# Layer-normalised multi-head attention followed by a top-two expert MLP

A Trainium2 kernel in raw Bass, and a series of changes to it. Each change is traced through the code, then its result is given.

Eight batches of 512 tokens are normalised, projected and stored in DRAM as high and low parts, which sp loads back as stacked Q and K strips. Tensor works through 16 groups per batch: score matmuls go to scalar through the rotating bX banks, while score maxima, attention sums and projections go to vector through the two bD buffers in one counted order, with s_d for filled and s_dd for taken. After batch 3 and four groups of batch 4, the experts run on rows that gpsimd scattered into slot_x, and their results go to slot_y. Gpsimd gathers those results back, and a combine adds the weighted rows to acc, which sp writes out. All ordering between engines is by explicit semaphores.

## The inputs

The reference program's inputs, by name, type and shape:

~~~text
L0_attn_x: float32 [8, 512, 128]
L0_attn_wq_w: float32 [128, 128]
L0_attn_wq_b: float32 [128]
L0_attn_wk_w: float32 [128, 128]
L0_attn_wk_b: float32 [128]
L0_attn_wv_w: float32 [128, 128]
L0_attn_wv_b: float32 [128]
L0_attn_wo_w: float32 [128, 128]
L0_attn_wo_b: float32 [128]
L0_ffn_gate_w: float32 [128, 8]
L0_ffn_c_fc: float32 [8, 128, 512]
L0_ffn_fc_bias: float32 [8, 1, 512]
L0_ffn_c_proj: float32 [8, 512, 128]
L0_ffn_proj_bias: float32 [8, 1, 128]
~~~

## The kernel

This version passes the check below. Parts that the changes do not touch are left out, as marked.

~~~python
from contextlib import ExitStack
import concourse.bass as bass
from concourse import mybir
from concourse.alu_op_type import AluOpType as ALU
F32 = mybir.dt.float32
F32R = mybir.dt.float32r
I32 = mybir.dt.int32
ACT = mybir.ActivationFunctionType
AX = mybir.AxisListType
P = 128
B, T, C = 8, 512, 128
H, DH = 16, 8
E, TOPK = 8, 2
HID = 4 * C
N = B * T
CAP = int(1.25 * N * TOPK / E)
SLOTS = E * CAP
NT = N // P
TT = T // P
HC = HID // P
ST = CAP // P
SCALE = float(DH) ** -0.5
EPS = 1e-5
MASKED = -float(2 ** 100)
UH = 8
UNITS = H // UH
GROUPS = 2 * TT
GB = UNITS * GROUPS
LEAD = 8
HALVES = 2 * UNITS
QUAD = 4
STRIP = P // QUAD
ROW_MASK = 3 * DH
ROW_MAX = ROW_MASK + 1
NR_MAX, NR_EXP = ROW_MASK + 1, ROW_MASK + 3
HI, LO = (1, 0), (0, 1)
BIGSLOT = 4.0 * SLOTS
CH = [(0, 512), (512, 512), (1024, 256)]
NCH = len(CH)
KN = TOPK * NT
EXPERTS_AFTER = 3
COMBINED_BY_POOL = 7
N_CONST, N_LATER = 8, 3
WR_DMAS, LOAD_DMAS, MAX_DMAS = 4, 8, 4
ZERO_DMAS = 10
D_FIRST = (LEAD + 4) * 2
D_TURN = GB * 2 + 3
D_EXPERTS_FROM = D_FIRST + EXPERTS_AFTER * D_TURN + D_TURN
GROUPS_BEFORE = (EXPERTS_AFTER + 1) * GB + 4
def taken_out(b):
    return D_FIRST + (b + 1) * D_TURN + (E * D_EXPERT if b > EXPERTS_AFTER else 0)
class Count:
    def __init__(self, since=0):
        self.count, self.since = 0, since
    def step(self, k=1):
        self.count += k
        self.since += k
    def value(self, k=0):
        return self.count + k
def x_filled(b, g):
    n = b * GB + g
    experts_before = E * HC * NCH if n >= GROUPS_BEFORE else 0
    attn_turned = (n - 2) // GB if n >= 2 else 0
    return 1 + 4 * (n + 1) + (n + 3) // 4 + attn_turned + experts_before
def maxima_taken(m):
    return x_filled(0, 4 * (m - 1)) + 1 if m else 1
BETWEEN = [("rows", 0), ("rows", 1), ("results", 0), ("rows", 2), ("results", 1), ("results", 2)]
D_EXPERT = len(BETWEEN)
def rows_item(e, c):
    return D_EXPERTS_FROM + (NCH + (e - 1) * D_EXPERT + BETWEEN.index(("rows", c)) if e else c)
def results_end(e):
    return D_EXPERTS_FROM + NCH + (e + 1) * D_EXPERT - (NCH if e == E - 1 else 0)
def build(nc, x, wq, wk, wv, gate, wo, bq, bk, bv, bo, c_fc, fcb, c_proj, pjb, ident_d, prefix_d, keys_d, tail_d, out):
    with ExitStack() as ctx:
        def sb(name, shape, dt=F32):
            return ctx.enter_context(nc.sbuf_tensor(name, shape, dt))
        def ps(name, shape=(P, 512)):
            return ctx.enter_context(nc.psum_tensor(name, list(shape), F32))
        def sem(name):
            return ctx.enter_context(nc.semaphore(name))
        q_rows = nc.dram_tensor("q_rows", [B, H, ROW_MASK, T], F32, kind="Internal").ap()
        k_rows = nc.dram_tensor("k_rows", [B, H, ROW_MAX, T], F32, kind="Internal").ap()
        slot_x = nc.dram_tensor("slot_x", [SLOTS, C], F32, kind="Internal").ap()
        slot_y = nc.dram_tensor("slot_y", [SLOTS, C], F32, kind="Internal").ap()
        ident = sb("ident", [P, P])
        prefix = sb("prefix", [P, P])
        prefix_r = sb("prefix_r", [P, P], F32R)
        ones_r = sb("ones_r", [P, P], F32R)
# ... lines 89 to 97 left out
        K = [sb(f"K{u}", [P, 2, T], F32R) for u in range(UNITS)]
        Q = [sb(f"Q{u}", [P, 2, T], F32R) for u in range(UNITS)]
# ... lines 100 to 171 left out
        s_gap = sem("s_gap")
        s_gexp = sem("s_gexp")
        s_ranks = sem("s_ranks")
        s_scan = sem("s_scan")
        s_prob = sem("s_prob")
        s_slots = sem("s_slots")
        s_put = [sem("s_put0"), sem("s_put1")]
        s_chain = sem("s_chain")
        s_load = [[sem(f"s_load{u}{q}") for q in range(2)] for u in range(UNITS)]
        s_x = sem("s_x")
        s_xd = sem("s_xd")
        s_pv = sem("s_pv")
        s_pvo = sem("s_pvo")
# ... lines 185 to 187 left out
        s_nq = [sem("s_nq0"), sem("s_nq1")]
        s_vaug = sem("s_vaug")
        s_w = [sem("s_w0"), sem("s_w1")]
        s_xe = sem("s_xe")
        s_xhi = sem("s_xhi")
        s_split = sem("s_split")
        s_zero = [sem("s_zero0"), sem("s_zero1")]
        s_slot = sem("s_slot")
        s_get = [[sem(f"s_get{b}{q}") for q in range(2)] for b in range(B)]
        s_comb_p = sem("s_comb_p")
        s_comb = sem("s_comb")
        s_out = sem("s_out")
        x_v = x.rearrange("(n p) c -> p n c", p=P)
        out_v = out.rearrange("(n p) c -> p n c", p=P)
        slot_x_v = slot_x.rearrange("(e s p) c -> e p s c", s=ST, p=P)
        slot_y_v = slot_y.rearrange("(e s p) c -> e p s c", s=ST, p=P)
        def rows(t, b, k=0, n=TT):
            return t[:, bass.ds(b * TT + k, n), :]
        def wait(eng, s, value):
            if value > 0:
                eng.wait_ge(s, value)
        def each_batch(step):
            for b in range(B):
                step(b, b % 2)
        def each_turn(turn):
            for b in range(B):
                turn(b, b == EXPERTS_AFTER, b == B - 1)
        def gathered(b, n):
            n += (b % 4) * TOPK * TT
            return xn_all[:, n, :] if b < 4 else hid_f[:, n * C:(n + 1) * C]
        block = ctx.enter_context(nc.Block())
        @block.sync
        def _(sp):
            def load_x(b):
                sp.dma_start(rows(acc, b), rows(x_v, b)).then_inc(s_xin[b], 16)
# ... lines 223 to 225 left out
            for t, src in ((wq_s, wq), (bq_s, bq), (wk_s, wk), (bk_s, bk)):
                sp.dma_start(t[:], src).then_inc(s_const, 16)
            sp.dma_start(wvg_s[:, 0:C], wv).then_inc(s_const, 16)
            sp.dma_start(wvg_s[:, C:C + E], gate).then_inc(s_const, 16)
            sp.dma_start(bv_s[:], bv.to_broadcast([P, C])).then_inc(s_const, 16)
            sp.dma_start(bo_s[:], bo.to_broadcast([P, C])).then_inc(s_const, 16)
            for b in range(2, B):
                load_x(b)
            for t, src in ((prefix, prefix_d), (keys, keys_d), (wo_s, wo)):
                sp.dma_start(t[:], src).then_inc(s_later, 16)
            def write_stacks(b, q):
                sp.wait_ge(s_lo, b * 2 + 2)
                for w, stack in ((0, q_rows), (1, k_rows)):
                    three = stack[b, :, 0:ROW_MASK, :].rearrange("h (c r) t -> h c (r t)", r=3)
                    sp.dma_start(three[:, :, 0:2 * T], parts[w, q].rearrange("p s t -> p (s t)")).then_inc(s_wr[b], 16)
                    sp.dma_start(three[:, :, 2 * T:3 * T], parts[w, q][:, HI[w], :]).then_inc(s_wr[b], 16)
            def load_quad(b, u, q):
                h0 = u * UH + QUAD * q
                if u == 0 and q == 0:
                    sp.wait_ge(s_wr[b], WR_DMAS * 16)
                    sp.wait_ge(s_wm[b % 2], b // 2 * 16 + 16)
                for h in range(QUAD):
                    for tile, stack, n in ((Q[u], q_rows, ROW_MASK), (K[u], k_rows, ROW_MAX)):
                        sp.dma_start(tile[STRIP * h:STRIP * h + n, q, :].bitcast(F32), stack[b, h0 + h]
                                     ).then_inc(s_load[u][q], 16)
            def max_rows(u, q, m):
                sp.wait_ge(s_xd, maxima_taken(m))
                for h in range(QUAD):
                    at = STRIP * h + ROW_MAX
                    sp.dma_start(Q[u][at:at + 2, q, :].bitcast(F32), nmT[q][2 * h:2 * h + 2, :].bitcast(F32)
                                 ).then_inc(s_nq[q], 16)
# ... lines 257 to 268 left out
            def load_rows(e):
                sp.dma_start(xe[:], slot_x_v[e]).then_inc(s_xe, 16)
            def load_expert(e):
                q = e % 2
                sp.dma_start(wfc[q][:], c_fc[e]).then_inc(s_w[q], 16)
                sp.dma_start(wpj[q][:], c_pj_v[e]).then_inc(s_w[q], 16)
                sp.dma_start(fcb_s[q][:], fcb[e]).then_inc(s_w[q], 16)
                sp.dma_start(pjb_s[q][:], pjb[e].to_broadcast([P, C])).then_inc(s_w[q], 16)
            def experts():
                for q in range(2):
                    sp.wait_ge(s_put[q], KN // 2 * 16)
                load_rows(0)
                sp.wait_ge(s_dd, rows_item(0, NCH - 1) + 1)
                load_rows(1)
                for e in range(E):
                    if e + 2 < E:
                        sp.wait_ge(s_dd, rows_item(e + 1, NCH - 1) + 1)
                        load_rows(e + 2)
                    sp.wait_ge(s_dd, results_end(e))
                    sp.dma_start(slot_y_v[e], ye[:]).then_inc(s_slot, 16)
                    if e + 2 < E:
                        load_expert(e + 2)
            c_pj_v = c_proj.rearrange("e (h p) c -> e p h c", p=P)
            def turn(b, with_experts, last):
                m = b * HALVES + 2
                if b == B - 2:
                    sp.wait_ge(s_x, x_filled(b, 3))
                    take_pool(0, 2)
                if last:
                    max_rows(1, 0, m)
                    max_rows(1, 1, m + 1)
                    take_pool(2, 4)
                    return
                sp.wait_ge(s_x, x_filled(b, 3))
                load_quad(b + 1, 0, 0)
                max_rows(1, 0, m)
                sp.wait_ge(s_x, x_filled(b, 7))
                load_quad(b + 1, 0, 1)
# ... lines 307 to 318 left out
            def put_out(b):
                sp.dma_start(rows(out_v, b), rows(acc, b)).then_inc(s_out, 16)
            def take_pool(start, stop):
                for b in range(start, stop):
                    sp.wait_ge(s_comb_p, b + 1)
                    put_out(b)
            each_turn(turn)
            take_pool(4, COMBINED_BY_POOL)
            for b in range(COMBINED_BY_POOL, B):
                sp.wait_ge(s_comb, b + 1 - COMBINED_BY_POOL)
                put_out(b)
            sp.wait_ge(s_out, B * 16)
        @block.gpsimd
        def _(pool):
            for tile in (*Q, *K):
                nc.gpsimd.memset(tile[:].bitcast(F32), 1.0).then_inc(s_ones, 1)
            pool.wait_ge(s_const, N_CONST * 16)
            pool.wait_ge(s_later, N_LATER * 16)
            nc.gpsimd.memset(ones_r[:].bitcast(F32), 1.0)
            nc.gpsimd.tensor_copy(prefix_r[:], prefix[:]).then_inc(s_prefix, 1)
            def front(b, q):
                pool.wait_ge(s_xn, b + 1)
                pool.wait_ge(s_xT, b + 1)
                wait(pool, s_wm[q], b // 2 * 16)
                if b > 0:
                    add_bv(b - 1)
                nc.gpsimd.tensor_scalar(mrow[q][:], xT[q][0:1, :], 0.0, MASKED, ALU.is_equal, ALU.mult).then_inc(s_mask, 1)
                pool.wait_ge(s_mask, b + 1)
                pool.dma_start(k_rows[bass.ds(b, 1), :, ROW_MASK, :], mrow[q][:, None, :].bitcast(F32).to_broadcast([1, H, T])
                               ).then_inc(s_wm[q], 16)
            def add_bv(b):
                pool.wait_ge(s_ve, b * 2 + 2)
                nc.gpsimd.tensor_tensor(rows(v_all, b), rows(v_all, b), bv_s[:, None, :].to_broadcast([P, TT, C]), ALU.add)
            each_batch(front)
            add_bv(B - 1)
            for n in range(2):
                nc.gpsimd.memset(v_aug[n][:], 0.0).then_inc(s_fill, 1)
                pool.wait_ge(s_fill, 1 + 3 * n)
                for q in range(2):
                    va = v_aug[n][:].rearrange("p j (u r) c -> p (j u) r c", u=UNITS)
                    nc.gpsimd.memset(va[:, :, 4 * q:4 * q + 4, 16 + q], 1.0).then_inc(s_fill, 1)
            steps = [0]
            def link(ins):
                ins.then_inc(s_slots, 1)
                steps[0] += 1
                pool.wait_ge(s_slots, steps[0])
            pool.wait_ge(s_ranks, 1)
            pool.wait_ge(s_scan, 1)
            flat = [t.rearrange("p n e -> p (n e)") for t in (scan[:], total[:], rank[:], hot[:].bitcast(F32))]
            link(nc.gpsimd.tensor_tensor(flat[0], flat[0], flat[1], ALU.subtract))
# ... lines 369 to 380 left out
            link(nc.gpsimd.tensor_tensor(put_f[:], put_f[:], slot_f[:], ALU.add))
            pool.wait_ge(s_prob, 1)
            nc.gpsimd.tensor_tensor(wgt[:], prob[:], keep[:], ALU.mult)
            link(nc.gpsimd.tensor_copy(put_i[:], put_f[:]))
            for b in range(B):
                pool.wait_ge(s_wr[b], WR_DMAS * 16)
            per = SLOTS * C // P // ZERO_DMAS
            nc.gpsimd.memset(hid_f[:, 0:per], 0.0).then_inc(s_fill, 1)
            pool.wait_ge(s_fill, 7)
            for h in range(ZERO_DMAS):
                pool.dma_start(slot_x.rearrange("(p h r) c -> h p (r c)", p=P, h=ZERO_DMAS)[h], hid_f[:, 0:per]
                               ).then_inc(s_zero[h % 2], 16)
                wait(pool, s_zero[1 - h % 2], (h + 1) // 2 * 16)
            pool.wait_ge(s_xn, B)
            pool.wait_ge(s_zero[(ZERO_DMAS - 1) % 2], ZERO_DMAS // 2 * 16)
            for k in range(TOPK):
                for n in range(NT):
                    col = k * NT + n
                    wait(pool, s_put[col % 2], col // 2 * 16)
                    pool.indirect_dma_start(slot_x, bass.IndirectOffsetOnAxis(ap=put_i[:, col:col + 1], axis=0),
                                            xn_all[:, n, :], None, bounds_check=SLOTS - 1, oob_is_err=False
                                            ).then_inc(s_put[col % 2], 16)
                    if col < 2 * B and col % 2 == 1:
                        b = col // 2
                        nc.gpsimd.tensor_tensor(rows(acc, b), rows(acc, b), bo_s[:, None, :].to_broadcast([P, TT, C]),
                                                ALU.add).then_inc(s_bo, 1)
            for e in range(E):
                q = e % 2
                pool.wait_ge(s_w[q], e // 2 * 64 + 64)
                wide = "p (h c) -> p h c"
                nc.gpsimd.tensor_tensor(wfc_parts[q][0][:].rearrange(wide, c=P), wfc[q][:].rearrange(wide, c=P),
                                        ones[:, None, :].to_broadcast([P, HC, P]), ALU.mult).then_inc(s_split, 1)
                pool.wait_ge(s_split, e * 2 + 1)
                nc.gpsimd.tensor_tensor(wfc_parts[q][1][:], wfc[q][:], wfc_parts[q][0][:].bitcast(F32), ALU.subtract
                                        ).then_inc(s_split, 1)
            def combine(b):
                for q in range(2):
                    pool.wait_ge(s_get[b][q], TOPK * TT // 2 * 16)
                pool.wait_ge(s_dd, taken_out(b))
                where = xn_all[:, :, :] if b < 4 else hid_f[:, 0:NT * C].rearrange("p (n c) -> p n c", c=C)
                n = b % 4 * TOPK * TT
                got = where[:, n:n + TOPK * TT, :].rearrange("p (k n) c -> p k n c", k=TOPK)
                weights = wgt[:].rearrange("p (k n) -> p k n", k=TOPK)[:, :, b * TT:(b + 1) * TT]
                for k in range(TOPK):
                    last = nc.gpsimd.tensor_tensor(got[:, k], got[:, k],
                                                   weights[:, k, :, None].to_broadcast([P, TT, C]), ALU.mult)
                link(last)
                link(nc.gpsimd.tensor_tensor(rows(acc, b), rows(acc, b), got[:, 0], ALU.add))
                nc.gpsimd.tensor_tensor(rows(acc, b), rows(acc, b), got[:, 1], ALU.add).then_inc(s_comb_p, 1)
            pool.wait_ge(s_slot, E * 16 + 16)
            for b in range(B):
                for k in range(TOPK):
                    for n in range(TT):
                        col = k * NT + b * TT + n
                        if k * TT + n >= 2:
                            pool.wait_ge(s_get[b][n % 2], (k * TT + n) // 2 * 16)
                        elif b > 0:
                            pool.wait_ge(s_get[b - 1][n % 2], TOPK * TT // 2 * 16)
                        pool.indirect_dma_start(gathered(b, k * TT + n), None, slot_y,
                                                bass.IndirectOffsetOnAxis(ap=get_i[:, col:col + 1], axis=0),
                                                bounds_check=SLOTS - 1, oob_is_err=False).then_inc(s_get[b][n % 2], 16)
                        if 0 < b <= EXPERTS_AFTER + 1 and (k, n) == (0, 2):
                            combine(b - 1)
            for b in range(EXPERTS_AFTER + 1, COMBINED_BY_POOL):
                combine(b)
        @block.scalar
        def _(act):
            def high(b, q):
                if b > 1:
                    act.wait_ge(s_wr[b - 2], WR_DMAS * 16)
                for w, bias in ((0, bq_s), (1, bk_s)):
                    act.wait_ge(s_qk, b * 2 + w + 1)
                    nc.scalar.activation(parts[w, q][:, HI[w], :].bitcast(F32R), bQK[w][:], ACT.Identity, bias=bias[:]
                                         ).then_inc(s_hi, 1)
            def values(b):
                for h in range(2):
                    act.wait_ge(s_vg, b * 2 + h + 1)
                    pv = bD[h][:, 0, 0:2 * (C + E)].rearrange("p (n c) -> p n c", n=2)
                    nc.scalar.copy(rows(v_all, b, 2 * h, 2), pv[:, :, 0:C])
                    nc.scalar.copy(rows(logit, b, 2 * h, 2), pv[:, :, C:C + E]).then_inc(s_ve, 1)
            def front(b, q):
                act.wait_ge(s_var, b + 1)
                if b == 0:
                    act.wait_ge(s_eps, 1)
                nc.scalar.activation(std[q][:], mv[q][:, :, 1], ACT.Sqrt, bias=eps[:]).then_inc(s_std, 1)
                if b > 0:
                    high(b - 1, 1 - q)
                    values(b - 1)
                act.wait_ge(s_tp, b + 1)
                wait(act, s_vg, (b - 1) * 2)
                wait(act, s_mask, b - 1)
                nc.scalar.copy(xT[q], bX[q][:]).then_inc(s_xT, 1)
            each_batch(front)
# ... lines 474 to 481 left out
            def next_x():
                act.wait_ge(s_x, x.value(1))
                return bX[x.value() % 3]
            def taken(ins):
                ins.then_inc(s_xd, 1)
                x.step()
            def maxima(m, q):
                wait(act, s_nq[q], m // 2 * (MAX_DMAS * 16))
                taken(nc.scalar.copy(nmT[q][:], next_x()[0:8, :]))
            def group(b, g, last=False, first=False):
                n = b * GB + g
                if g % 4 == 1 and not (last and g // 4 == 3):
# ... lines 494 to 506 left out
            def take_attnT():
                taken(nc.scalar.copy(attnT[:], next_x()[:]))
            def fill_v(b):
                wait(act, s_pv, (b - 1) * GB)
                if b == 0:
                    act.wait_ge(s_fill, 6)
                va = v_aug[b % 2][:].rearrange("p j (u r) c -> p (j u) r c", u=UNITS)
                vs = rows(v_all, b).rearrange("p j (u r c) -> p (j u) r c", u=UNITS, c=DH)
                for q in range(2):
                    last = nc.scalar.copy(va[:, :, 4 * q:4 * q + 4, DH * q:DH * (q + 1)], vs[:, :, 4 * q:4 * q + 4, :])
                last.then_inc(s_vaug, 1)
            def sums(unit):
                act.wait_ge(s_pv, (unit + 1) * GROUPS)
                nc.scalar.copy(pv_s[:], bPV[:]).then_inc(s_pvo, 1)
            def experts():
                for e in range(E):
                    q = e % 2
                    for c, (c0, w) in enumerate(CH):
                        item = rows_item(e, c)
                        act.wait_ge(s_d, item + 1)
                        nc.scalar.copy(xeT[0][:, c0:c0 + w], bD[item % 2][:, 0, 0:w]).then_inc(s_xhi, 1)
                    for hc in range(HC):
                        for c, (c0, w) in enumerate(CH):
                            taken(nc.scalar.activation(hid[:, hc, c0:c0 + w], next_x()[:, 0:w], ACT.Gelu,
                                                       bias=fcb_s[q][:, hc:hc + 1]))
# ... lines 532 to 535 left out
            def turn(b, with_experts, last):
                for g in range(4, GB):
                    group(b, g, last)
                if last:
                    sums(b * UNITS + 1)
                    take_attnT()
                    return
                for g in range(4):
                    group(b + 1, g)
                if with_experts:
                    experts()
            each_turn(turn)
        @block.vector
        def _(dve):
            chain = [0]
            def link(ins):
                ins.then_inc(s_chain, 1)
                chain[0] += 1
                dve.wait_ge(s_chain, chain[0])
            F = 2
            def moments(b, q):
                dve.wait_ge(s_xin[b], 16)
                for k in range(TT):
                    last = nc.vector.bn_stats(stats[q][:, k, :], rows(acc, b, k, 1).rearrange("p n c -> p (n c)"))
                last.then_inc(s_chain, 1)
                dve.wait_ge(s_chain, b * F + 1 if b == 0 else b * F)
                for k in range(TT):
                    last = nc.vector.bn_aggr(mv[q][:, k, :], stats[q][:, k, :])
                last.then_inc(s_var, 1)
            def norm(b, q):
                dve.wait_ge(s_std, b + 1)
                nc.vector.reciprocal(rstd[q][:], std[q][:]).then_inc(s_chain, 1)
                dve.wait_ge(s_chain, (b + 1) * F if b == B - 1 else (b + 1) * F + 1)
                for k in range(TT):
                    last = nc.vector.tensor_scalar(rows(xn_all, b, k, 1).rearrange("p n c -> p (n c)"),
                                                   rows(acc, b, k, 1).rearrange("p n c -> p (n c)"),
                                                   mv[q][:, k, 0:1], rstd[q][:, k:k + 1], ALU.subtract, ALU.mult)
                last.then_inc(s_xn, 1)
            def late(b, q):
                for w, bias in ((0, bq_s), (1, bk_s)):
                    dve.wait_ge(s_hi, b * 2 + w + 1)
                    nc.vector.scalar_tensor_tensor(out=parts[w, q][:, LO[w], :].bitcast(F32R), in0=bQK[w][:], scalar=bias[:],
                                                   in1=parts[w, q][:, HI[w], :], op0=ALU.add, op1=ALU.subtract).then_inc(s_lo, 1)
            def front(b, q):
                if b < B - 1:
                    moments(b + 1, 1 - q)
                norm(b, q)
                if b > 0:
                    late(b - 1, 1 - q)
            nc.vector.memset(eps[:], EPS).then_inc(s_eps, 1)
            nc.vector.memset(ones[:], 1.0).then_inc(s_slot, 16)
            moments(0, 0)
            each_batch(front)
            late(B - 1, 1)
            chain[0] = B * F
            dve.wait_ge(s_later, N_LATER * 16)
            lg = logit[:]
            hot_k = hot[:].rearrange("p (k n) e -> p k n e", k=TOPK)
            wide = [P, NT, E]
            dve.wait_ge(s_ve, 2 * B)
            for k in range(TOPK):
                link(nc.vector.tensor_reduce(top[:, k, :], lg, AX.X, ALU.max))
# ... lines 598 to 603 left out
                else:
                    link(ins)
                    link(nc.vector.scalar_tensor_tensor(out=lg, in0=hot_k[:, k].bitcast(F32), scalar=MASKED, in1=lg, op0=ALU.mult,
                                                        op1=ALU.add))
            nc.vector.tensor_tensor(gap[:], top[:, 1, :], top[:, 0, :], ALU.subtract).then_inc(s_gap, 1)
            d = Count()
            own = Count()
            own.step(chain[0])
            def chained(ins):
                ins.then_inc(s_chain, 1)
                own.step()
                dve.wait_ge(s_chain, own.value())
            def bank():
                return bD[d.value() % 2]
            def take():
                dve.wait_ge(s_d, d.value(1))
            def scores_max(s):
                q, k = (s // TT) % 2, s % TT
                for pair in range(2):
                    take()
                    nc.vector.tensor_reduce(nmax[q][:, k, 2 * pair:2 * pair + 2], bank()[:], AX.X, ALU.max, negate=True
                                            ).then_inc(s_dd, 1)
                    d.step()
                if k == TT - 1:
                    dve.wait_ge(s_dd, d.value())
                    chained(nc.vector.tensor_copy(nmhl[q][:, :, :, 0], nmax[q][:]))
                    nc.vector.tensor_tensor(nmhl[q][:, :, :, 1], nmax[q][:], nmhl[q][:, :, :, 0].bitcast(F32), ALU.subtract
                                            ).then_inc(s_nm, 1)
            def normalise(u):
                take()
                src = bank()[:, 0, :].rearrange("p (k c) -> p k c", c=P)
                sums = bank()[:, 0, :].rearrange("p (kg c) -> p kg c", c=32)[:, :, 2 * DH:2 * DH + 2]
                chained(nc.vector.reciprocal(rsum[:].rearrange("p k g q -> p (k g) q"), sums))
                for q in range(2):
                    o = attn[:, :, u * 64 + q * 32:u * 64 + (q + 1) * 32].rearrange("p k (g c) -> p k g c", c=DH)
                    i0 = src.rearrange("p k (g c) -> p k g c", c=32)[:, :, :, DH * q:DH * (q + 1)]
                    last = nc.vector.tensor_tensor(o, i0, rsum[:, :, :, q:q + 1].to_broadcast([P, TT, 4, DH]), ALU.mult)
                last.then_inc(s_dd, 1)
                d.step()
            def take_out(b):
                dve.wait_ge(s_bo, b + 1)
                take()
                nc.vector.tensor_tensor(rows(acc, b), bank()[:, 0, :].rearrange("p (k c) -> p k c", c=C), rows(acc, b), ALU.add
                                        ).then_inc(s_dd, 1)
                d.step()
            def experts():
                def rows_in(e, c):
                    c0, w = CH[c]
                    dve.wait_ge(s_xhi, e * NCH + c + 1)
                    nc.vector.tensor_tensor(xeT[1][:, c0:c0 + w], bank()[:, 0, 0:w], xeT[0][:, c0:c0 + w].bitcast(F32),
                                        ALU.subtract).then_inc(s_dd, 1)
                    d.step()
                def results(e, c):
                    if c == 0:
                        dve.wait_ge(s_slot, e * 16 + 16)
                    take()
                    c0, w = CH[c]
                    k0, nk = c0 // P, w // P
                    nc.vector.tensor_tensor(ye[:, k0:k0 + nk, :], bank()[:, 0, 0:w].rearrange("p (k c) -> p k c", c=C),
                                            pjb_s[e % 2][:, None, :].to_broadcast([P, nk, C]), ALU.add).then_inc(s_dd, 1)
                    d.step()
                for c in range(NCH):
                    rows_in(0, c)
                for e in range(E - 1):
                    for kind, c in BETWEEN:
                        if kind == "rows":
                            rows_in(e + 1, c)
                        else:
                            results(e, c)
                for c in range(NCH):
                    results(E - 1, c)
            def combine(b):
                for q in range(2):
                    dve.wait_ge(s_get[b][q], TOPK * TT // 2 * 16)
                dve.wait_ge(s_dd, d.value())
                for k in range(TOPK):
                    for n in range(TT):
                        t, col = b * TT + n, k * NT + b * TT + n
                        last = nc.vector.scalar_tensor_tensor(out=acc[:, t, :], in0=gathered(b, k * TT + n),
                                                              scalar=wgt[:, col:col + 1], in1=acc[:, t, :], op0=ALU.mult,
                                                              op1=ALU.add)
                    if k == 0:
                        chained(last)
                last.then_inc(s_comb, 1)
            def group(b, g, last=False, first=False):
                if not last or g + LEAD < GB:
                    scores_max((g + LEAD) % UH)
                if g == 1 and not first:
                    normalise(1)
                if g == 3 and not first:
                    take_out(b - 1)
                if g == GROUPS + 1:
                    normalise(0)
            scores_max(0)
            dve.wait_ge(s_gexp, 1)
            chained(nc.vector.tensor_scalar(kmax[:], gap[:], 1.0, None, ALU.add))
            chained(nc.vector.reciprocal(prob[:, 0:NT], kmax[:]))
            nc.vector.tensor_tensor(prob[:, NT:KN], prob[:, 0:NT], gap[:], ALU.mult).then_inc(s_prob, 1)
            dve.wait_ge(s_ranks, 1)
            for e in range(E):
                last = nc.vector.tensor_tensor_scan(scan[:, :, e], ones[:, 0:KN], total[:, :, e], 0.0, ALU.mult, ALU.add)
# ... lines 705 to 709 left out
            def turn(b, with_experts, last):
                for g in range(4, GB):
                    group(b, g, last)
                if last:
                    dve.wait_ge(s_dd, d.value())
                    normalise(1)
                    take_out(b)
# ... lines 717 to 724 left out
        def _(pe):
            def products(b, q):
                pe.wait_ge(s_xT, b + 1)
                pe.wait_ge(s_const, N_CONST * 16)
                for w, weights in ((0, wq_s), (1, wk_s)):
                    wait(pe, s_lo, b * 2 - 1 + w)
                    nc.tensor.matmul(bQK[w][:], weights[:], xT[q], start=True, stop=True).then_inc(s_qk, 1)
                for h in range(2):
                    wait(pe, s_ve, b * 2 - 1 + h)
                    for n in range(2):
                        k = 2 * h + n
# ... lines 736 to 738 left out
            def front(b, q):
                if b > 0:
                    products(b - 1, 1 - q)
                pe.wait_ge(s_xn, b + 1)
                wait(pe, s_xT, b - 1)
                for k in range(TT):
                    last = nc.tensor.transpose(bX[q][:, k * P:(k + 1) * P], rows(xn_all, b, k, 1).rearrange("p n c -> p (n c)"),
                                               ident[:])
                last.then_inc(s_tp, 1)
# ... lines 748 to 751 left out
            hot_f = hot[:].rearrange("p n e -> p (n e)")
            def free():
                wait(pe, s_dd, d.value(-1))
                return bD[d.value() % 2]
            def done(ins):
                ins.then_inc(s_d, 1)
                d.step()
            def strip(tile, q, h, rows_used, cols=slice(0, T)):
                return tile[STRIP * h:STRIP * h + rows_used, q, cols]
            x = Count()
            def next_x():
                wait(pe, s_xd, x.value(-2))
                return bX[x.value() % 3]
            def filled(ins):
                ins.then_inc(s_x, 1)
                x.step()
            def scores_for_max(b, u, s, pair):
                q, k = s // TT, s % TT
                if k == 0 and pair == 0:
                    pe.wait_ge(s_load[u][q], b * (LOAD_DMAS * 16) + LOAD_DMAS * 16)
                to = free()
                for n in range(2):
                    h = 2 * pair + n
                    rows_used = slice(STRIP * h, STRIP * h + NR_MAX)
                    last = nc.tensor.matmul(to[:, n, :], Q[u][rows_used, q, k * P:(k + 1) * P], K[u][rows_used, q, :],
                                            start=True, stop=True)
                done(last)
            def unused_products():
                to = free()
                for n in range(2):
                    at = STRIP * n
                    nc.tensor.matmul(to[:, n, :], Q[1][at:at + NR_MAX, 1, 0:P], K[1][at:at + NR_MAX, 1, :], start=True, stop=True)
            def maxima(m, q):
                pe.wait_ge(s_nm, m + 1)
                to = next_x()
                for k in range(TT):
                    last = nc.tensor.transpose(to[0:8, k * P:(k + 1) * P],
                                               nmhl[q][:, k, :, :].rearrange("p h s -> p (h s)").bitcast(F32), ident[:])
                filled(last)
            def scores(b, g, h):
                u, q, j = g // GROUPS, (g % GROUPS) // 4, g % 4
                if j == 0 and h == 0:
                    pe.wait_ge(s_nq[q], (b * UNITS + u) * (MAX_DMAS * 16) + MAX_DMAS * 16)
                rows_used = slice(STRIP * h, STRIP * h + NR_EXP)
                filled(nc.tensor.matmul(next_x()[:], K[u][rows_used, q, j * P:(j + 1) * P], Q[u][rows_used, q, :],
                                        start=True, stop=True))
                if h == QUAD - 1:
                    exp_done[b * GB + g] = x.value()
            exp_done = {}
            def with_v(b, g):
                u, q, j = g // GROUPS, (g % GROUPS) // 4, g % 4
                pe.wait_ge(s_xd, exp_done[b * GB + g])
                if g == 0:
                    pe.wait_ge(s_vaug, b + 1)
                if g % GROUPS == 0:
                    wait(pe, s_pvo, b * UNITS + u)
                for h in range(QUAD):
                    last = nc.tensor.matmul(bPV[32 * h:32 * h + 32, :], v_aug[b % 2][:, j, u * UH + QUAD * q + h, :],
                                            probs[:, (g % 2) * 4 + h, :], start=(g % GROUPS == 0),
                                            stop=(g % GROUPS == GROUPS - 1))
                last.then_inc(s_pv, 1)
            def turned(src, to, n=TT):
                for k in range(n):
                    last = nc.tensor.transpose(to[:, k * P:(k + 1) * P], src(k), ident[:])
                return last
            def output_sums(b, u):
                pe.wait_ge(s_pvo, b * UNITS + u + 1)
                done(turned(lambda k: pv_s[:, k * P:(k + 1) * P], free()[:, 0, :]))
            def project(x_since):
                pe.wait_ge(s_xd, x.value(-x_since))
                to = free()
                for k in range(TT):
                    last = nc.tensor.matmul(to[:, 0, k * P:(k + 1) * P], attnT[:, k * P:(k + 1) * P], wo_s[:], start=True,
                                            stop=True)
                done(last)
            def attn_turned(since=2):
                pe.wait_ge(s_dd, d.value(-since))
                filled(turned(lambda k: attn[:, k, :], next_x()))
            def group(b, g, last=False, first=False):
                def ahead(pair):
                    head = g + LEAD
                    if head < GB:
                        scores_for_max(b, head // UH, head % UH, pair)
                    elif not last:
                        scores_for_max(b + 1, 0, head - GB, pair)
                    else:
                        unused_products()
                if g % 4 == 1 and not (last and g // 4 == 3):
                    maxima(b * HALVES + g // 4 + 1, (g // 4 + 1) % 2)
                scores(b, g, 0)
                ahead(0)
                scores(b, g, 1)
                ahead(1)
# ... lines 845 to 858 left out
            def experts():
                def rows_in(e, c):
                    pe.wait_ge(s_xe, e * 16 + 16)
                    c0, w = CH[c]
                    done(turned(lambda k: xe[:, c0 // P + k, :], free()[:, 0, :], w // P))
                    return d.value()
                def up(e, chunks):
                    q = e % 2
                    pe.wait_ge(s_split, e * 2 + 2)
                    for hc in range(HC):
                        for c, (c0, w) in enumerate(CH):
                            if hc == 0:
                                pe.wait_ge(s_xhi, e * NCH + c + 1)
                            hi, lo = (t[:, hc * P:(hc + 1) * P] for t in wfc_parts[q])
                            to = next_x()[:, 0:w]
                            nc.tensor.matmul(to, lo, xeT[0][:, c0:c0 + w], start=True, stop=False)
                            nc.tensor.matmul(to, hi, xeT[0][:, c0:c0 + w], start=False, stop=False)
                            if hc == 0:
                                pe.wait_ge(s_dd, chunks[c])
                            filled(nc.tensor.matmul(to, hi, xeT[1][:, c0:c0 + w], start=False, stop=True))
                            gelu_done[c] = x.value()
                gelu_done = [0] * NCH
                def down(e, c):
                    c0, w = CH[c]
                    pe.wait_ge(s_xd, gelu_done[c])
                    to = free()
                    for k in range(w // P):
                        for hc in range(HC):
                            last = nc.tensor.matmul(to[:, 0, k * P:(k + 1) * P], hid[:, hc, c0 + k * P:c0 + (k + 1) * P],
                                                    wpj[e % 2][:, hc, :], start=(hc == 0), stop=(hc == HC - 1))
                    done(last)
                chunks = [rows_in(0, c) for c in range(NCH)]
                for e in range(E - 1):
                    up(e, chunks)
                    chunks = []
                    for kind, c in BETWEEN:
                        if kind == "rows":
                            chunks.append(rows_in(e + 1, c))
                        else:
                            down(e, c)
                up(E - 1, chunks)
                for c in range(NCH):
                    down(E - 1, c)
# ... lines 902 to 912 left out
            def keep_clock(n):
                for _ in range(n):
                    nc.tensor.matmul(bPV[:], ones_r[:], hot_f, start=True, stop=True)
# ... lines 916 to 941 left out
def kernel(L0_attn_x, L0_attn_wq_w, L0_attn_wq_b, L0_attn_wk_w, L0_attn_wk_b, L0_attn_wv_w, L0_attn_wv_b, L0_attn_wo_w,
# ... lines 943 to 946 left out
    def turned(w):
        return np.ascontiguousarray(np.asarray(w).T)
# ... lines 949 to 953 left out
    ins = {
# ... lines 955 to 964 left out
        "keys": np.tile(keys, (P, 1)),
# ... lines 966 to 969 left out
    for name, a in ins.items():
        a = np.ascontiguousarray(a)
        arrays[f"in_{name}"] = a
        args.append(nc.dram_tensor(f"in_{name}", a.shape, mybir.dt.from_np(a.dtype), kind="ExternalInput").ap())
    out = nc.dram_tensor("out_0", [N, C], F32, kind="ExternalOutput").ap()
# ... lines 975 to 978 left out
~~~

## The check

Each version is built for the chip and then run in the instruction-level simulator with its race detector on. The run must end, and the outputs must be finite and agree with the reference within bounds. A version can fail by a data race (a PSUM bank conflict among them), a semaphore race, a deadlock, NaN or inf, wrong values, a read of memory that it has not written, or a refusal by the build. The simulator fills memory that was never written with NaN and refuses most reads of bytes that still belong to an earlier tile.

## Change 1, to the kernel above

~~~diff
--- before.py
+++ after.py
@@ -26,7 +26,7 @@
 UNITS = H // UH
 GROUPS = 2 * TT
 GB = UNITS * GROUPS
-LEAD = 8
+LEAD = 7
 HALVES = 2 * UNITS
 QUAD = 4
 STRIP = P // QUAD
@@ -39,7 +39,7 @@
 NCH = len(CH)
 KN = TOPK * NT
 EXPERTS_AFTER = 3
-COMBINED_BY_POOL = 7
+COMBINED_BY_POOL = 4
 N_CONST, N_LATER = 8, 3
 WR_DMAS, LOAD_DMAS, MAX_DMAS = 4, 8, 4
 ZERO_DMAS = 10
@@ -47,8 +47,7 @@
 D_TURN = GB * 2 + 3
 D_EXPERTS_FROM = D_FIRST + EXPERTS_AFTER * D_TURN + D_TURN
 GROUPS_BEFORE = (EXPERTS_AFTER + 1) * GB + 4
-def taken_out(b):
-    return D_FIRST + (b + 1) * D_TURN + (E * D_EXPERT if b > EXPERTS_AFTER else 0)
+COMBINED_AT = {GROUPS_BEFORE + 13 + 7 * b: b for b in range(COMBINED_BY_POOL, B - 1)}
 class Count:
     def __init__(self, since=0):
         self.count, self.since = 0, since
@@ -297,7 +296,7 @@
                 if last:
                     max_rows(1, 0, m)
                     max_rows(1, 1, m + 1)
-                    take_pool(2, 4)
+                    take_pool(2, COMBINED_BY_POOL)
                     return
                 sp.wait_ge(s_x, x_filled(b, 3))
                 load_quad(b + 1, 0, 0)
@@ -323,7 +322,6 @@
                     sp.wait_ge(s_comb_p, b + 1)
                     put_out(b)
             each_turn(turn)
-            take_pool(4, COMBINED_BY_POOL)
             for b in range(COMBINED_BY_POOL, B):
                 sp.wait_ge(s_comb, b + 1 - COMBINED_BY_POOL)
                 put_out(b)
@@ -416,10 +414,7 @@
             def combine(b):
                 for q in range(2):
                     pool.wait_ge(s_get[b][q], TOPK * TT // 2 * 16)
-                pool.wait_ge(s_dd, taken_out(b))
-                where = xn_all[:, :, :] if b < 4 else hid_f[:, 0:NT * C].rearrange("p (n c) -> p n c", c=C)
-                n = b % 4 * TOPK * TT
-                got = where[:, n:n + TOPK * TT, :].rearrange("p (k n) c -> p k n c", k=TOPK)
+                got = xn_all[:, b * TOPK * TT:(b + 1) * TOPK * TT, :].rearrange("p (k n) c -> p k n c", k=TOPK)
                 weights = wgt[:].rearrange("p (k n) -> p k n", k=TOPK)[:, :, b * TT:(b + 1) * TT]
                 for k in range(TOPK):
                     last = nc.gpsimd.tensor_tensor(got[:, k], got[:, k],
@@ -439,10 +434,8 @@
                         pool.indirect_dma_start(gathered(b, k * TT + n), None, slot_y,
                                                 bass.IndirectOffsetOnAxis(ap=get_i[:, col:col + 1], axis=0),
                                                 bounds_check=SLOTS - 1, oob_is_err=False).then_inc(s_get[b][n % 2], 16)
-                        if 0 < b <= EXPERTS_AFTER + 1 and (k, n) == (0, 2):
+                        if 0 < b <= COMBINED_BY_POOL and (k, n) == (0, 2):
                             combine(b - 1)
-            for b in range(EXPERTS_AFTER + 1, COMBINED_BY_POOL):
-                combine(b)
         @block.scalar
         def _(act):
             def high(b, q):
@@ -694,6 +687,8 @@
                     take_out(b - 1)
                 if g == GROUPS + 1:
                     normalise(0)
+                if b * GB + g in COMBINED_AT:
+                    combine(COMBINED_AT[b * GB + g])
             scores_max(0)
             dve.wait_ge(s_gexp, 1)
             chained(nc.vector.tensor_scalar(kmax[:], gap[:], 1.0, None, ALU.add))
@@ -776,11 +771,6 @@
                     last = nc.tensor.matmul(to[:, n, :], Q[u][rows_used, q, k * P:(k + 1) * P], K[u][rows_used, q, :],
                                             start=True, stop=True)
                 done(last)
-            def unused_products():
-                to = free()
-                for n in range(2):
-                    at = STRIP * n
-                    nc.tensor.matmul(to[:, n, :], Q[1][at:at + NR_MAX, 1, 0:P], K[1][at:at + NR_MAX, 1, :], start=True, stop=True)
             def maxima(m, q):
                 pe.wait_ge(s_nm, m + 1)
                 to = next_x()
@@ -835,7 +825,7 @@
                     elif not last:
                         scores_for_max(b + 1, 0, head - GB, pair)
                     else:
-                        unused_products()
+                        nc.tensor.matmul(free()[:, 1, :], ones_r[:], hot_f, start=True, stop=True)
                 if g % 4 == 1 and not (last and g // 4 == 3):
                     maxima(b * HALVES + g // 4 + 1, (g // 4 + 1) % 2)
                 scores(b, g, 0)
~~~

The change lowers LEAD to 7, lets gpsimd combine four batches and vector combine batches 4 to 6 between groups at COMBINED_AT, drops taken_out, and swaps unused_products for a matmul of ones_r and hot_f. Two things are to be checked: whether every combine(b) updates acc only after take_out(b) and its gathers, and whether tensor and vector still use bD items in one order that matches D_FIRST.

`COMBINED_AT` is {109: 4, 116: 5, 123: 6}. On vector `take_out(b)` belongs to group(b + 1, 3), numbers 83, 99 and 115 for those batches, and each combine first waits for s_get[b][q] at 64, its four gathers of that parity, and `dve.wait_ge(s_dd, d.value())`. For batches 0 to 3 gpsimd's gathers follow s_slot >= 144, the memset's 16 plus eight slot_y DMAs. Sp issues the last of these at s_dd >= results_end(7) = 210, past item 162, by which take_out(3) is counted. The gathers wait for no later vector work, so every moved combine is ordered and no circle forms.

Each group moves two score items on both engines while g + 7 < 16 or the batch is not last. Two normalise steps and a take_out make D_TURN = 35, so D_FIRST = 22 gives D_EXPERTS_FROM = 162. `maxima` at g = 4j + 1 needs head 4j + 7, which group 4j issues. The filler matmul calls no done(), and free() has waited until its bank's last item was taken, so the counts stay aligned.

Verdict: it passes the check.

Result: the version passed the check.

## Change 2, on top of change 1

~~~diff
--- before.py
+++ after.py
@@ -47,6 +47,10 @@
 D_TURN = GB * 2 + 3
 D_EXPERTS_FROM = D_FIRST + EXPERTS_AFTER * D_TURN + D_TURN
 GROUPS_BEFORE = (EXPERTS_AFTER + 1) * GB + 4
+def put_after(i):
+    return 1 + i * (GROUPS_BEFORE - 12) // KN
+def got_after(i):
+    return GROUPS_BEFORE + 1 + i * (B * GB - GROUPS_BEFORE - 4) // KN
 COMBINED_AT = {GROUPS_BEFORE + 13 + 7 * b: b for b in range(COMBINED_BY_POOL, B - 1)}
 class Count:
     def __init__(self, since=0):
@@ -174,7 +178,7 @@
         s_scan = sem("s_scan")
         s_prob = sem("s_prob")
         s_slots = sem("s_slots")
-        s_put = [sem("s_put0"), sem("s_put1")]
+        s_put = sem("s_put")
         s_chain = sem("s_chain")
         s_load = [[sem(f"s_load{u}{q}") for q in range(2)] for u in range(UNITS)]
         s_x = sem("s_x")
@@ -190,9 +194,9 @@
         s_xe = sem("s_xe")
         s_xhi = sem("s_xhi")
         s_split = sem("s_split")
-        s_zero = [sem("s_zero0"), sem("s_zero1")]
+        s_zero = sem("s_zero")
         s_slot = sem("s_slot")
-        s_get = [[sem(f"s_get{b}{q}") for q in range(2)] for b in range(B)]
+        s_get = [sem(f"s_get{b}") for b in range(B)]
         s_comb_p = sem("s_comb_p")
         s_comb = sem("s_comb")
         s_out = sem("s_out")
@@ -274,8 +278,7 @@
                 sp.dma_start(fcb_s[q][:], fcb[e]).then_inc(s_w[q], 16)
                 sp.dma_start(pjb_s[q][:], pjb[e].to_broadcast([P, C])).then_inc(s_w[q], 16)
             def experts():
-                for q in range(2):
-                    sp.wait_ge(s_put[q], KN // 2 * 16)
+                sp.wait_ge(s_put, KN * 16)
                 load_rows(0)
                 sp.wait_ge(s_dd, rows_item(0, NCH - 1) + 1)
                 load_rows(1)
@@ -387,17 +390,17 @@
             pool.wait_ge(s_fill, 7)
             for h in range(ZERO_DMAS):
                 pool.dma_start(slot_x.rearrange("(p h r) c -> h p (r c)", p=P, h=ZERO_DMAS)[h], hid_f[:, 0:per]
-                               ).then_inc(s_zero[h % 2], 16)
-                wait(pool, s_zero[1 - h % 2], (h + 1) // 2 * 16)
+                               ).then_inc(s_zero, 16)
+                wait(pool, s_zero, h * 16)
             pool.wait_ge(s_xn, B)
-            pool.wait_ge(s_zero[(ZERO_DMAS - 1) % 2], ZERO_DMAS // 2 * 16)
+            pool.wait_ge(s_zero, ZERO_DMAS * 16)
             for k in range(TOPK):
                 for n in range(NT):
                     col = k * NT + n
-                    wait(pool, s_put[col % 2], col // 2 * 16)
+                    pool.wait_ge(s_pv, put_after(col))
                     pool.indirect_dma_start(slot_x, bass.IndirectOffsetOnAxis(ap=put_i[:, col:col + 1], axis=0),
                                             xn_all[:, n, :], None, bounds_check=SLOTS - 1, oob_is_err=False
-                                            ).then_inc(s_put[col % 2], 16)
+                                            ).then_inc(s_put, 16)
                     if col < 2 * B and col % 2 == 1:
                         b = col // 2
                         nc.gpsimd.tensor_tensor(rows(acc, b), rows(acc, b), bo_s[:, None, :].to_broadcast([P, TT, C]),
@@ -412,8 +415,7 @@
                 nc.gpsimd.tensor_tensor(wfc_parts[q][1][:], wfc[q][:], wfc_parts[q][0][:].bitcast(F32), ALU.subtract
                                         ).then_inc(s_split, 1)
             def combine(b):
-                for q in range(2):
-                    pool.wait_ge(s_get[b][q], TOPK * TT // 2 * 16)
+                pool.wait_ge(s_get[b], TOPK * TT * 16)
                 got = xn_all[:, b * TOPK * TT:(b + 1) * TOPK * TT, :].rearrange("p (k n) c -> p k n c", k=TOPK)
                 weights = wgt[:].rearrange("p (k n) -> p k n", k=TOPK)[:, :, b * TT:(b + 1) * TT]
                 for k in range(TOPK):
@@ -427,13 +429,10 @@
                 for k in range(TOPK):
                     for n in range(TT):
                         col = k * NT + b * TT + n
-                        if k * TT + n >= 2:
-                            pool.wait_ge(s_get[b][n % 2], (k * TT + n) // 2 * 16)
-                        elif b > 0:
-                            pool.wait_ge(s_get[b - 1][n % 2], TOPK * TT // 2 * 16)
+                        pool.wait_ge(s_pv, got_after((b * TOPK + k) * TT + n))
                         pool.indirect_dma_start(gathered(b, k * TT + n), None, slot_y,
                                                 bass.IndirectOffsetOnAxis(ap=get_i[:, col:col + 1], axis=0),
-                                                bounds_check=SLOTS - 1, oob_is_err=False).then_inc(s_get[b][n % 2], 16)
+                                                bounds_check=SLOTS - 1, oob_is_err=False).then_inc(s_get[b], 16)
                         if 0 < b <= COMBINED_BY_POOL and (k, n) == (0, 2):
                             combine(b - 1)
         @block.scalar
@@ -666,8 +665,7 @@
                 for c in range(NCH):
                     results(E - 1, c)
             def combine(b):
-                for q in range(2):
-                    dve.wait_ge(s_get[b][q], TOPK * TT // 2 * 16)
+                dve.wait_ge(s_get[b], TOPK * TT * 16)
                 dve.wait_ge(s_dd, d.value())
                 for k in range(TOPK):
                     for n in range(TT):
~~~

The change merges the paired semaphores s_put, s_zero and s_get[b] into single ones, and paces the scatters and gathers by s_pv through put_after and got_after. Two things are to be checked: whether each wait on s_zero has a value that only the intended DMAs can have produced, and whether every s_pv threshold is reached without tensor needing work that gpsimd holds back.

Turn h issues DMA h with `.then_inc(s_zero, 16)` and then runs `wait(pool, s_zero, h * 16)`. At h = 0 the value is 0 and the helper emits nothing, so DMA 1 is issued with DMA 0 still in flight. The wait at h = 1 asks for 16 while the two can bring 32. The Trainium skill's DMA page says a DMA issued from GpSimd posts sixteen separate increments and that two in flight fill a shared count together, so DMA 0, DMA 1 or a mixture can satisfy it. That is a semaphore race. On a chip no data would suffer: the scatters into slot_x follow `pool.wait_ge(s_zero, ZERO_DMAS * 16)`, the full 160.

put_after runs from 1 to 56. take_out(3), counted before the expert items, needs batch 3's sums and so s_pv = 64. The last gathers of batches 4, 5 and 6 ask for 103, 110 and 117, while the normalise step before each vector combine already needs 104, 112 and 120. The pacing holds; the check stops at the earlier s_zero wait.

Verdict: it fails with a semaphore race.

Result: the version failed with a semaphore race.

~~~text
SemaphoreRace: Pool (I-781) waits for semaphore $166 s_zero >= 16, which can be met by Pool (I-778) (incremented it to 16) and also by Pool (I-779) (incremented it to 32): on hardware the wait may pass after either.
~~~

## Change 3, on top of change 1

~~~diff
--- before.py
+++ after.py
@@ -26,14 +26,14 @@
 UNITS = H // UH
 GROUPS = 2 * TT
 GB = UNITS * GROUPS
-LEAD = 7
+LEAD = 8
 HALVES = 2 * UNITS
 QUAD = 4
 STRIP = P // QUAD
 ROW_MASK = 3 * DH
 ROW_MAX = ROW_MASK + 1
 NR_MAX, NR_EXP = ROW_MASK + 1, ROW_MASK + 3
-HI, LO = (1, 0), (0, 1)
+HI, LO = 1, 0
 BIGSLOT = 4.0 * SLOTS
 CH = [(0, 512), (512, 512), (1024, 256)]
 NCH = len(CH)
@@ -41,7 +41,7 @@
 EXPERTS_AFTER = 3
 COMBINED_BY_POOL = 4
 N_CONST, N_LATER = 8, 3
-WR_DMAS, LOAD_DMAS, MAX_DMAS = 4, 8, 4
+WR_DMAS, LOAD_DMAS, MAX_DMAS = 2, 16, 4
 ZERO_DMAS = 10
 D_FIRST = (LEAD + 4) * 2
 D_TURN = GB * 2 + 3
@@ -77,8 +77,8 @@
             return ctx.enter_context(nc.psum_tensor(name, list(shape), F32))
         def sem(name):
             return ctx.enter_context(nc.semaphore(name))
-        q_rows = nc.dram_tensor("q_rows", [B, H, ROW_MASK, T], F32, kind="Internal").ap()
-        k_rows = nc.dram_tensor("k_rows", [B, H, ROW_MAX, T], F32, kind="Internal").ap()
+        q_rows = nc.dram_tensor("q_rows", [B, H, DH, 2, T], F32, kind="Internal").ap()
+        k_rows = nc.dram_tensor("k_rows", [B, H, DH + 1, 2, T], F32, kind="Internal").ap()
         slot_x = nc.dram_tensor("slot_x", [SLOTS, C], F32, kind="Internal").ap()
         slot_y = nc.dram_tensor("slot_y", [SLOTS, C], F32, kind="Internal").ap()
         ident = sb("ident", [P, P])
@@ -235,18 +235,21 @@
             def write_stacks(b, q):
                 sp.wait_ge(s_lo, b * 2 + 2)
                 for w, stack in ((0, q_rows), (1, k_rows)):
-                    three = stack[b, :, 0:ROW_MASK, :].rearrange("h (c r) t -> h c (r t)", r=3)
-                    sp.dma_start(three[:, :, 0:2 * T], parts[w, q].rearrange("p s t -> p (s t)")).then_inc(s_wr[b], 16)
-                    sp.dma_start(three[:, :, 2 * T:3 * T], parts[w, q][:, HI[w], :]).then_inc(s_wr[b], 16)
+                    sp.dma_start(stack[b, :, 0:DH].rearrange("h c s t -> h c (s t)"), parts[w, q].rearrange("p s t -> p (s t)")
+                                 ).then_inc(s_wr[b], 16)
             def load_quad(b, u, q):
                 h0 = u * UH + QUAD * q
                 if u == 0 and q == 0:
                     sp.wait_ge(s_wr[b], WR_DMAS * 16)
                     sp.wait_ge(s_wm[b % 2], b // 2 * 16 + 16)
                 for h in range(QUAD):
-                    for tile, stack, n in ((Q[u], q_rows, ROW_MASK), (K[u], k_rows, ROW_MAX)):
-                        sp.dma_start(tile[STRIP * h:STRIP * h + n, q, :].bitcast(F32), stack[b, h0 + h]
-                                     ).then_inc(s_load[u][q], 16)
+                    at = STRIP * h
+                    for start, stop, tile, src in (
+                            (0, 2 * DH, Q[u], q_rows[b, h0 + h, :, HI, :][None, :, :].to_broadcast([2, DH, T])),
+                            (2 * DH, ROW_MASK, Q[u], q_rows[b, h0 + h, :, LO, :]),
+                            (0, 2 * DH, K[u], k_rows[b, h0 + h, 0:DH].rearrange("c s t -> s c t")),
+                            (2 * DH, ROW_MAX, K[u], k_rows[b, h0 + h, :, HI, :])):
+                        sp.dma_start(tile[at + start:at + stop, q, :].bitcast(F32), src).then_inc(s_load[u][q], 16)
             def max_rows(u, q, m):
                 sp.wait_ge(s_xd, maxima_taken(m))
                 for h in range(QUAD):
@@ -342,7 +345,7 @@
                     add_bv(b - 1)
                 nc.gpsimd.tensor_scalar(mrow[q][:], xT[q][0:1, :], 0.0, MASKED, ALU.is_equal, ALU.mult).then_inc(s_mask, 1)
                 pool.wait_ge(s_mask, b + 1)
-                pool.dma_start(k_rows[bass.ds(b, 1), :, ROW_MASK, :], mrow[q][:, None, :].bitcast(F32).to_broadcast([1, H, T])
+                pool.dma_start(k_rows[bass.ds(b, 1), :, DH, HI, :], mrow[q][:, None, :].bitcast(F32).to_broadcast([1, H, T])
                                ).then_inc(s_wm[q], 16)
             def add_bv(b):
                 pool.wait_ge(s_ve, b * 2 + 2)
@@ -443,7 +446,7 @@
                     act.wait_ge(s_wr[b - 2], WR_DMAS * 16)
                 for w, bias in ((0, bq_s), (1, bk_s)):
                     act.wait_ge(s_qk, b * 2 + w + 1)
-                    nc.scalar.activation(parts[w, q][:, HI[w], :].bitcast(F32R), bQK[w][:], ACT.Identity, bias=bias[:]
+                    nc.scalar.activation(parts[w, q][:, HI, :].bitcast(F32R), bQK[w][:], ACT.Identity, bias=bias[:]
                                          ).then_inc(s_hi, 1)
             def values(b):
                 for h in range(2):
@@ -567,8 +570,8 @@
             def late(b, q):
                 for w, bias in ((0, bq_s), (1, bk_s)):
                     dve.wait_ge(s_hi, b * 2 + w + 1)
-                    nc.vector.scalar_tensor_tensor(out=parts[w, q][:, LO[w], :].bitcast(F32R), in0=bQK[w][:], scalar=bias[:],
-                                                   in1=parts[w, q][:, HI[w], :], op0=ALU.add, op1=ALU.subtract).then_inc(s_lo, 1)
+                    nc.vector.scalar_tensor_tensor(out=parts[w, q][:, LO, :].bitcast(F32R), in0=bQK[w][:], scalar=bias[:],
+                                                   in1=parts[w, q][:, HI, :], op0=ALU.add, op1=ALU.subtract).then_inc(s_lo, 1)
             def front(b, q):
                 if b < B - 1:
                     moments(b + 1, 1 - q)
@@ -771,6 +774,11 @@
                     last = nc.tensor.matmul(to[:, n, :], Q[u][rows_used, q, k * P:(k + 1) * P], K[u][rows_used, q, :],
                                             start=True, stop=True)
                 done(last)
+            def unused_products():
+                to = free()
+                for n in range(2):
+                    at = STRIP * n
+                    nc.tensor.matmul(to[:, n, :], Q[1][at:at + NR_MAX, 1, 0:P], K[1][at:at + NR_MAX, 1, :], start=True, stop=True)
             def maxima(m, q):
                 pe.wait_ge(s_nm, m + 1)
                 to = next_x()
@@ -825,7 +833,7 @@
                     elif not last:
                         scores_for_max(b + 1, 0, head - GB, pair)
                     else:
-                        nc.tensor.matmul(free()[:, 1, :], ones_r[:], hot_f, start=True, stop=True)
+                        unused_products()
                 if g % 4 == 1 and not (last and g // 4 == 3):
                     maxima(b * HALVES + g // 4 + 1, (g // 4 + 1) % 2)
                 scores(b, g, 0)
~~~

The change stores each high and low part once in q_rows and k_rows, builds the stacked Q and K rows in load_quad's DMAs, and restores LEAD 8 and unused_products. Two things are to be checked: whether load_quad's rows pair high and low parts correctly and read only written bytes of k_rows, and whether the waits on s_wr and s_load match the new DMA counts.

`write_stacks` stores low at 0 and high at 1, after s_lo reaches 2b + 2, so vector's low parts and the high parts they were made from exist. In a strip, Q rows 0-15 are the high part twice and rows 16-23 the low part. K rows 0-7 are low and 8-15 high ("c s t -> s c t"), and rows 16-23 high. The products are high by low, high by high and low by high. K row 24 is [DH, HI], which gpsimd's mask DMA writes and s_wm covers. [DH, LO] is unwritten, but the K reads take 0:DH of both parts and all nine rows of HI only.

Two stacks give two DMAs, so the waits on `WR_DMAS * 16` ask for 32. Four heads times four DMAs give 256 per load, and `scores_for_max` waits for b * 256 + 256. `unused_products` always writes half 0 from strip 0 and half 1 from strip 1, after free() has waited for the bank's last item, so no two different strips write one bank unordered.

Verdict: it passes the check.

Result: the version passed the check.

## Change 4, on top of change 1

~~~diff
--- before.py
+++ after.py
@@ -47,6 +47,10 @@
 D_TURN = GB * 2 + 3
 D_EXPERTS_FROM = D_FIRST + EXPERTS_AFTER * D_TURN + D_TURN
 GROUPS_BEFORE = (EXPERTS_AFTER + 1) * GB + 4
+def put_after(i):
+    return 1 + i * (GROUPS_BEFORE - 12) // KN
+def got_after(i):
+    return GROUPS_BEFORE + 1 + i * (B * GB - GROUPS_BEFORE - 4) // KN
 COMBINED_AT = {GROUPS_BEFORE + 13 + 7 * b: b for b in range(COMBINED_BY_POOL, B - 1)}
 class Count:
     def __init__(self, since=0):
@@ -174,7 +178,7 @@
         s_scan = sem("s_scan")
         s_prob = sem("s_prob")
         s_slots = sem("s_slots")
-        s_put = [sem("s_put0"), sem("s_put1")]
+        s_put = sem("s_put")
         s_chain = sem("s_chain")
         s_load = [[sem(f"s_load{u}{q}") for q in range(2)] for u in range(UNITS)]
         s_x = sem("s_x")
@@ -192,7 +196,7 @@
         s_split = sem("s_split")
         s_zero = [sem("s_zero0"), sem("s_zero1")]
         s_slot = sem("s_slot")
-        s_get = [[sem(f"s_get{b}{q}") for q in range(2)] for b in range(B)]
+        s_get = [sem(f"s_get{b}") for b in range(B)]
         s_comb_p = sem("s_comb_p")
         s_comb = sem("s_comb")
         s_out = sem("s_out")
@@ -274,8 +278,7 @@
                 sp.dma_start(fcb_s[q][:], fcb[e]).then_inc(s_w[q], 16)
                 sp.dma_start(pjb_s[q][:], pjb[e].to_broadcast([P, C])).then_inc(s_w[q], 16)
             def experts():
-                for q in range(2):
-                    sp.wait_ge(s_put[q], KN // 2 * 16)
+                sp.wait_ge(s_put, KN * 16)
                 load_rows(0)
                 sp.wait_ge(s_dd, rows_item(0, NCH - 1) + 1)
                 load_rows(1)
@@ -394,10 +397,10 @@
             for k in range(TOPK):
                 for n in range(NT):
                     col = k * NT + n
-                    wait(pool, s_put[col % 2], col // 2 * 16)
+                    pool.wait_ge(s_pv, put_after(col))
                     pool.indirect_dma_start(slot_x, bass.IndirectOffsetOnAxis(ap=put_i[:, col:col + 1], axis=0),
                                             xn_all[:, n, :], None, bounds_check=SLOTS - 1, oob_is_err=False
-                                            ).then_inc(s_put[col % 2], 16)
+                                            ).then_inc(s_put, 16)
                     if col < 2 * B and col % 2 == 1:
                         b = col // 2
                         nc.gpsimd.tensor_tensor(rows(acc, b), rows(acc, b), bo_s[:, None, :].to_broadcast([P, TT, C]),
@@ -412,8 +415,7 @@
                 nc.gpsimd.tensor_tensor(wfc_parts[q][1][:], wfc[q][:], wfc_parts[q][0][:].bitcast(F32), ALU.subtract
                                         ).then_inc(s_split, 1)
             def combine(b):
-                for q in range(2):
-                    pool.wait_ge(s_get[b][q], TOPK * TT // 2 * 16)
+                pool.wait_ge(s_get[b], TOPK * TT * 16)
                 got = xn_all[:, b * TOPK * TT:(b + 1) * TOPK * TT, :].rearrange("p (k n) c -> p k n c", k=TOPK)
                 weights = wgt[:].rearrange("p (k n) -> p k n", k=TOPK)[:, :, b * TT:(b + 1) * TT]
                 for k in range(TOPK):
@@ -427,13 +429,10 @@
                 for k in range(TOPK):
                     for n in range(TT):
                         col = k * NT + b * TT + n
-                        if k * TT + n >= 2:
-                            pool.wait_ge(s_get[b][n % 2], (k * TT + n) // 2 * 16)
-                        elif b > 0:
-                            pool.wait_ge(s_get[b - 1][n % 2], TOPK * TT // 2 * 16)
+                        pool.wait_ge(s_pv, got_after((b * TOPK + k) * TT + n))
                         pool.indirect_dma_start(gathered(b, k * TT + n), None, slot_y,
                                                 bass.IndirectOffsetOnAxis(ap=get_i[:, col:col + 1], axis=0),
-                                                bounds_check=SLOTS - 1, oob_is_err=False).then_inc(s_get[b][n % 2], 16)
+                                                bounds_check=SLOTS - 1, oob_is_err=False).then_inc(s_get[b], 16)
                         if 0 < b <= COMBINED_BY_POOL and (k, n) == (0, 2):
                             combine(b - 1)
         @block.scalar
@@ -666,8 +665,7 @@
                 for c in range(NCH):
                     results(E - 1, c)
             def combine(b):
-                for q in range(2):
-                    dve.wait_ge(s_get[b][q], TOPK * TT // 2 * 16)
+                dve.wait_ge(s_get[b], TOPK * TT * 16)
                 dve.wait_ge(s_dd, d.value())
                 for k in range(TOPK):
                     for n in range(TT):
~~~

The change gives the scatters one s_put and each batch's gathers one s_get[b], pacing both by s_pv through put_after and got_after, while s_zero stays a pair. Two things are to be checked: whether every wait on s_put and s_get[b] asks for the full count of its DMAs, and whether each s_pv threshold can be reached before any engine blocks on the DMA behind it.

The 64 scatters add 1024 to s_put, and sp waits once, for `KN * 16` = 1024. Eight gathers add 128 to s_get[b], and both combines wait for `TOPK * TT * 16` = 128. The intermediate waits are replaced by waits on s_pv, which tensor raises once per group, so each wait on s_put or s_get[b] can pass only after all its DMAs. Scatters still follow both s_zero semaphores at 80, five DMAs each.

put_after goes from 1 to 56. The bias additions end behind put_after(15) = 14, while take_out(0) needs batch 0's sums, s_pv = 16. Sp's turn(3) waits for x_filled(3, 7), group 55's scores, before its experts(), and take_out(3), counted before the expert items, needs s_pv = 64. Threshold 56 is therefore met before tensor's experts need scattered rows.

The last gathers of batches 4, 5 and 6 need 103, 110 and 117. Vector's combines sit at groups 109, 116 and 123, after normalise steps at 105, 113 and 121 whose sums required s_pv 104, 112 and 120. Each gather is already released when vector blocks on it.

Verdict: it passes the check.

Result: the version passed the check.

## Change 5, on top of change 3

~~~diff
--- before.py
+++ after.py
@@ -774,11 +774,6 @@
                     last = nc.tensor.matmul(to[:, n, :], Q[u][rows_used, q, k * P:(k + 1) * P], K[u][rows_used, q, :],
                                             start=True, stop=True)
                 done(last)
-            def unused_products():
-                to = free()
-                for n in range(2):
-                    at = STRIP * n
-                    nc.tensor.matmul(to[:, n, :], Q[1][at:at + NR_MAX, 1, 0:P], K[1][at:at + NR_MAX, 1, :], start=True, stop=True)
             def maxima(m, q):
                 pe.wait_ge(s_nm, m + 1)
                 to = next_x()
@@ -833,7 +828,7 @@
                     elif not last:
                         scores_for_max(b + 1, 0, head - GB, pair)
                     else:
-                        unused_products()
+                        nc.tensor.matmul(free()[:, 1, :], ones_r[:], hot_f, start=True, stop=True)
                 if g % 4 == 1 and not (last and g // 4 == 3):
                     maxima(b * HALVES + g // 4 + 1, (g // 4 + 1) % 2)
                 scores(b, g, 0)
~~~

The change removes unused_products and issues in its place, in the last batch, one matmul of ones_r and hot_f into the second half of the bank from free(). Two things are to be checked: whether free() orders this uncounted write after vector's last read of that bD bank, and whether ones_r and hot_f are fully written and no longer changing when tensor reads them.

In the last batch g = 8 to 15 call the new matmul twice each. free() waits for s_dd at `d.value(-1)` and returns `bD[d.value() % 2]`, whose last counted item is d - 2; s_dd at d - 1 says vector has taken it. No done() follows, so a repeat writes the same half from the same 128-row stationary, and the Trainium skill's TensorE page has matmuls complete in program order. Half 1 receives 512 fp32 columns, a whole 2 KiB bank. `output_sums` and `project` fill half 0, where normalise and take_out read, and vector skips `scores_max` once g + LEAD reaches 16. The write therefore disturbs no reader.

Gpsimd sets ones_r before s_prefix. Vector's router picks hot before it raises s_gap, and gpsimd takes hot into `flat` for the slot arithmetic and waits for s_prob, which vector raises later still, ahead of its scatters. Gpsimd raises s_split after those scatters, and tensor's `up` waits for s_split in the experts, which run after batch 3. By batch 7 tensor is ordered behind that work, and both operands are complete.

Verdict: it passes the check.

Result: the version passed the check.
